# A change to a kernel

A Trainium2 kernel in Tile for eight cores. Each change is traced through the code before it is run; then its result is given, and at the end why.

## The inputs

From the reference program:

~~~python
kernel_name = 'mk_conv_preact_d2_conv_nchw256_7c378b'
~~~

The reference program's inputs, by name, type and shape, before any split over the cores:

~~~text
x: bfloat16 [2, 256, 64, 64]
L0_conv_gamma: bfloat16 [256]
L0_conv_beta: bfloat16 [256]
L0_conv_W_in: bfloat16 [1024, 256]
L0_conv_conv_w: bfloat16 [512, 1, 4]
L0_conv_conv_b: bfloat16 [512]
L0_conv_W_xp: bfloat16 [48, 512]
L0_conv_W_dt: bfloat16 [512, 16]
L0_conv_b_dt: bfloat16 [512]
L0_conv_A_log: bfloat16 [512, 16]
L0_conv_D: bfloat16 [512]
L0_conv_W_out: bfloat16 [256, 512]
L0_conv_W1: bfloat16 [1024, 256]
L0_conv_b1: bfloat16 [1024]
L0_conv_W2: bfloat16 [256, 1024]
L0_conv_b2: bfloat16 [256]
L1_conv_qkv_w: bfloat16 [768, 256]
L1_conv_qkv_b: bfloat16 [768]
~~~

## The kernel

This version passes the check below.

~~~python
from concourse import mybir
import concourse.bass as bass
F32 = mybir.dt.float32
BF = mybir.dt.bfloat16
ALU = mybir.AluOpType
AF = mybir.ActivationFunctionType
AX = mybir.AxisListType
G8 = [list(range(8))]
SC = 32 ** -0.5
LNEXP = "natural_log_exp_and_others"
def input_shard_spec():
    return {"L0_conv_A_log": (("core_a", "core_b", "hbm"), None)}
def kernel(tc, ins, outs):
    nc = tc.nc
    out = outs[0]
    x = ins["x"].rearrange("b c h w -> b c (h w)")
    W = {k[8:]: v for k, v in ins.items() if k != "x"}
    psp = nc.sync.partition_id()
    pact = nc.scalar.partition_id()
    pdve = nc.vector.partition_id()
    from contextlib import ExitStack
    es = ExitStack()
    with es:
        cp = es.enter_context(tc.sbuf_pool(name="const", bufs=1))
        wk = es.enter_context(tc.sbuf_pool(name="work", bufs=1))
        dp = es.enter_context(tc.tile_pool(name="dram", bufs=2, space=bass.MemoryType.DRAM))
        misc = es.enter_context(tc.psum_pool(name="misc", bufs=2))
        yps = es.enter_context(tc.psum_pool(name="yps", bufs=1))
        sps = es.enter_context(tc.psum_pool(name="sps", bufs=2))
        pvp = es.enter_context(tc.psum_pool(name="pvp", bufs=1))
        def mp():
            return misc.tile([128, 512], F32, name="mp", tag="mp")
        def bc(ap, shape):
            return ap.to_broadcast(shape)
        xs = [cp.tile([128, 2, 4, 131], BF, name=f"xs{b}") for b in range(2)]
        with nc.allow_non_contiguous_dma(reason="small"):
            for b in range(2):
                xb = x[b].rearrange("(ct p) t -> p ct t", p=128)
                nc.sync.dma_start(out=xs[b][:, :, 0, 3:131], in_=xb[:, :, bass.ds(psp * 128, 128)])
                nc.sync.dma_start(out=xs[b][:, :, 0, 0:3], in_=xb[:, :, bass.ds((psp * 128 + 4093) % 4096, 3)])
                for s in range(1, 4):
                    nc.sync.dma_start(out=xs[b][:, :, s, :], in_=xb[:, :, bass.ds(psp * 128 + (1024 * s - 3), 131)])
            win_n = wk.tile([128, 4, 256], BF, name="win_n", tag="dtb", bufs=5)
            nc.scalar.dma_start(out=win_n[:], in_=W["W_in"][0:512].rearrange("(p b) c -> p b c", b=4))
            wz_n = wk.tile([128, 4, 256], BF, name="wz_n", tag="dtb", bufs=5)
            nc.scalar.dma_start(out=wz_n[:], in_=W["W_in"][512:1024].rearrange("(p b) c -> p b c", b=4))
            cw_n = cp.tile([128, 4, 4], BF, name="cw_n")
            nc.scalar.dma_start(out=cw_n[:], in_=W["conv_w"].rearrange("(p b) o k -> p b (o k)", b=4))
            vecs = cp.tile([128, 3, 4], BF, name="vecs")
            for j, nm in enumerate(("conv_b", "b_dt", "D")):
                nc.scalar.dma_start(out=vecs[:, j, :], in_=W[nm].rearrange("(p b) -> p b", b=4))
            gb = cp.tile([128, 3, 2], BF, name="gb")
            for j, nm in enumerate(("gamma", "beta", "b2")):
                nc.scalar.dma_start(out=gb[:, j, :], in_=W[nm].rearrange("(ct p) -> p ct", p=128))
            wxp_n = wk.tile([48, 512], BF, name="wxp_n", tag="xy")
            nc.scalar.dma_start(out=wxp_n[:], in_=W["W_xp"][:, :])
            wdt_n = cp.tile([128, 4, 16], BF, name="wdt_n")
            nc.scalar.dma_start(out=wdt_n[:], in_=W["W_dt"].rearrange("(p b) r -> p b r", b=4))
            alog = cp.tile([128, 4, 2], BF, name="alog")
            for n in range(8):
                nc.scalar.dma_start(out=alog[16 * n:16 * n + 16], in_=W["A_log"].rearrange("(a b) (h n) -> n a b h", b=4, n=8)[n])
            wo_n = wk.tile([128, 2, 512], BF, name="wo_n", tag="dtb", bufs=5)
            nc.scalar.dma_start(out=wo_n[:], in_=W["W_out"].rearrange("(ct p) d -> p ct d", p=128))
            w1_n = wk.tile([128, 8, 256], BF, name="w1_n", tag="dtb", bufs=5)
            nc.scalar.dma_start(out=w1_n[:], in_=W["W1"].rearrange("(m p) c -> p m c", p=128))
            w2_n = wk.tile([128, 2, 1024], BF, name="w2_n", tag="dtb", bufs=5)
            nc.scalar.dma_start(out=w2_n[:], in_=W["W2"].rearrange("(ct p) h -> p ct h", p=128))
            b1row = cp.tile([1, 1024], BF, name="b1row")
            nc.scalar.dma_start(out=b1row[:], in_=W["b1"].rearrange("(o h) -> o h", o=1))
            wq_n = cp.tile([96, 256], BF, name="wq_n")
            bq = cp.tile([128, 3], BF, name="bq")
            nc.vector.memset(bq[:], 0.0)
            bv2 = W["qkv_b"].rearrange("(h o) -> h o", o=1)
            for z in range(3):
                nc.scalar.dma_start(out=wq_n[32 * z:32 * z + 32, :], in_=W["qkv_w"][bass.ds(pact * 32 + 256 * z, 32), :])
                for h in range(2):
                    nc.scalar.dma_start(out=bq[64 * h:64 * h + 32, z:z + 1], in_=bv2[bass.ds(pact * 32 + 256 * z, 32), :])
        ident = cp.tile([128, 128], BF, name="ident")
        nc.gpsimd.memset(ident[:], 1.0)
        nc.gpsimd.affine_select(out=ident[:], in_=ident[:], compare_op=ALU.is_equal, fill=0.0, base=0, pattern=[[-1, 128]], channel_multiplier=1)
        gmat = cp.tile([128, 16, 8], F32, name="gmat")
        nc.gpsimd.memset(gmat[:], 0.125)
        nc.gpsimd.affine_select(out=gmat[:], in_=gmat[:], compare_op=ALU.is_ge, fill=0.0, base=0, pattern=[[-8, 16], [0, 8]], channel_multiplier=1)
        nc.gpsimd.affine_select(out=gmat[:], in_=gmat[:], compare_op=ALU.is_ge, fill=0.0, base=7, pattern=[[8, 16], [0, 8]], channel_multiplier=-1)
        ones256 = cp.tile([128, 128], BF, name="ones256")
        nc.gpsimd.memset(ones256[:], 1.0 / 256.0)
        onerow = cp.tile([1, 128], BF, name="onerow")
        nc.gpsimd.memset(onerow[:], 1.0)
        eps = cp.tile([128, 1], F32, name="eps")
        nc.gpsimd.memset(eps[:], 1e-5)
        mk = cp.tile([128, 8], F32, name="mk")
        nc.gpsimd.memset(mk[:], 1.0)
        nc.gpsimd.memset(mk[:, 0:1], 0.0)
        sel = cp.tile([128, 4, 64], BF, name="sel")
        nc.gpsimd.memset(sel[:], 0.0)
        isum = ident[:].rearrange("p (n a) -> p a n", a=16)
        seln = cp.tile([128, 16], F32, name="seln")
        nc.vector.tensor_reduce(seln[:], isum, axis=AX.X, op=ALU.add)
        for b4 in range(4):
            nc.vector.tensor_copy(sel[:, b4, 16 * b4:16 * b4 + 16], seln[:])
        i2 = wk.tile([128, 2, 256], BF, name="i2", tag="hid")
        nc.gpsimd.memset(i2[:], 0.0)
        for ct in range(2):
            nc.vector.tensor_copy(i2[:, ct, 128 * ct:128 * ct + 128], ident[:])
        xsel = cp.tile([128, 2, 32], BF, name="xsel")
        nc.vector.tensor_copy(xsel[:], i2[:, :, bass.ds(pdve * 32, 32)])
        vf = cp.tile([128, 3, 4], F32, name="vf")
        nc.vector.tensor_copy(vf[:], vecs[:])
        gbf = cp.tile([128, 3, 2], F32, name="gbf")
        nc.vector.tensor_copy(gbf[:], gb[:])
        cwf = cp.tile([128, 16], F32, name="cwf")
        nc.vector.tensor_copy(cwf[:], cw_n[:].rearrange("p b k -> p (b k)"))
        bqf = cp.tile([128, 3], F32, name="bqf")
        nc.vector.tensor_copy(bqf[:], bq[:])
        st = cp.tile([128, 4, 2], F32, name="st")
        stf = cp.tile([128, 4, 2], F32, name="stf")
        for b in range(2):
            for ct in range(2):
                b6 = wk.tile([128, 6], F32, name="b6", tag="b6", bufs=4)
                nc.vector.bn_stats(out=b6[:], in_=xs[b][:, ct, :, 3:131])
                nc.vector.bn_aggr(out=st[:, 2 * b + ct, :], in_=b6[:])
        nc.vector.tensor_copy(stf[:, :, 0], st[:, :, 0])
        nc.vector.tensor_mul(stf[:, :, 1], st[:, :, 0], st[:, :, 0])
        nc.vector.tensor_add(stf[:, :, 1], stf[:, :, 1], st[:, :, 1])
        sta = cp.tile([128, 8, 8], F32, name="sta")
        with tc.collective(replica_groups=G8, shared_outs=[sta[:]], sems=1) as cc:
            inc = cc.remote_dma_broadcast_einops(sta[:], stf[:].rearrange("p a b -> p (a b)"), remote_sem=cc.sems[0], repeat="R p f -> S p R f")
            cc.wait_inc(cc.sems[0], inc, acquire=[sta[:]])
        nc.scalar.preload_act_table_set(LNEXP)
        aneg = cp.tile([128, 8], F32, name="aneg")
        nc.scalar.activation(aneg[:], alog[:].rearrange("p b h -> p (b h)"), AF.Exp)
        nc.vector.tensor_scalar(aneg[:], aneg[:], -1.0, None, ALU.mult)
        diag = wk.tile([128, 16, 128], BF, name="diag", tag="h", bufs=3)
        for j in range(16):
            nc.vector.tensor_scalar(diag[:, j, :], ident[:], cwf[:, j:j + 1], None, ALU.mult)
        wtap = cp.tile([128, 2, 4, 512], BF, name="wtap")
        for ct in range(2):
            for b4 in range(4):
                ps = mp()
                nc.tensor.matmul(ps[:], win_n[:, b4, ct * 128:ct * 128 + 128], diag[:, 4 * b4:4 * b4 + 4, :], start=True, stop=True)
                if b4 % 2:
                    nc.vector.tensor_copy(wtap[:, ct, b4, :], ps[:])
                else:
                    nc.scalar.copy(wtap[:, ct, b4, :], ps[:])
        wzT = cp.tile([128, 2, 4, 128], BF, name="wzT")
        for ct in range(2):
            ps = mp()
            for b4 in range(4):
                nc.tensor.matmul(ps[:, b4 * 128:b4 * 128 + 128], wz_n[:, b4, ct * 128:ct * 128 + 128], ident[:], start=True, stop=True)
            nc.vector.tensor_copy(wzT[:, ct].rearrange("p b q -> p (b q)"), ps[:])
        wdx = cp.tile([128, 4, 16], BF, name="wdx")
        wBC = cp.tile([128, 4, 32, 16], BF, name="wBC")
        ps = mp()
        psv = ps[:, 0:192].rearrange("p (b o) -> p b o", b=4)
        wxv = wxp_n[:].rearrange("o (p b) -> o b p", b=4)
        for b4 in range(4):
            nc.tensor.matmul(psv[:, b4, :], wxv[:, b4, :], ident[0:48, 0:48], start=True, stop=True)
        nc.vector.tensor_copy(wdx[:], psv[:, :, 0:16])
        nc.vector.tensor_copy(wBC[:], psv[:, :, 16:48].unsqueeze(3).to_broadcast([128, 4, 32, 16]))
        wdT = cp.tile([16, 4, 128], BF, name="wdT")
        ps = mp()
        for b4 in range(4):
            nc.tensor.matmul(ps[0:16, b4 * 128:b4 * 128 + 128], wdt_n[:, b4, :], ident[:], start=True, stop=True)
        nc.vector.tensor_copy(wdT[:].rearrange("r b p -> r (b p)"), ps[0:16, :])
        def gn(avg, k, nm):
            m = cp.tile([128, k], F32, name=nm + "m")
            v = cp.tile([128, k], F32, name=nm + "v")
            r = cp.tile([128, k], F32, name=nm + "r")
            nmr = cp.tile([128, k], F32, name=nm + "n")
            nc.vector.tensor_copy(m[:], avg[:, :, 0])
            nc.vector.tensor_mul(v[:], m[:], m[:])
            nc.vector.tensor_sub(v[:], avg[:, :, 1], v[:])
            nc.scalar.activation(v[:], v[:], AF.Ln, bias=eps[:])
            nc.scalar.activation(r[:], v[:], AF.Exp, scale=-0.5)
            nc.vector.scalar_tensor_tensor(nmr[:], m[:], -1.0, r[:], ALU.mult, ALU.mult)
            return m, r, nmr
        sred = cp.tile([128, 8], F32, name="sred")
        nc.vector.tensor_reduce(sred[:], sta[:].rearrange("p r f -> p f r"), axis=AX.X, op=ALU.add)
        ps = mp()
        nc.tensor.matmul(ps[:, 0:8], gmat[:].rearrange("p g e -> p (g e)"), sred[:], start=True, stop=True)
        avg1 = cp.tile([128, 4, 2], F32, name="avg1")
        nc.vector.tensor_scalar(avg1[:].rearrange("p a b -> p (a b)"), ps[:, 0:8], 0.125, None, ALU.mult)
        _, r1, nmr1 = gn(avg1, 4, "g1")
        st_b = [dict() for _ in range(2)]
        def pre(b):
            d = st_b[b]
            xg = wk.tile([128, 2, 524], BF, name=f"xg", tag="da", bufs=3)
            for ct in range(2):
                nc.vector.tensor_scalar(xg[:, ct, :], xs[b][:, ct].rearrange("p s i -> p (s i)"), r1[:, 2 * b + ct:2 * b + ct + 1], nmr1[:, 2 * b + ct:2 * b + ct + 1], ALU.mult, ALU.add)
            sq = wk.tile([128, 2, 524], BF, name="sq", tag="da", bufs=3)
            nc.vector.tensor_mul(sq[:], xg[:], xg[:])
            yn = cp.tile([128, 2, 4, 131], BF, name=f"yn{b}", tag="yn")
            d["yn"] = yn
            ynf = yn[:].rearrange("p c s i -> p c (s i)")
            for h in range(2):
                sl = slice(262 * h, 262 * h + 262)
                pm, pe = mp(), mp()
                for ct in range(2):
                    nc.tensor.matmul(pm[:, 0:262], ones256[:], xg[:, ct, sl], start=ct == 0, stop=ct == 1)
                for ct in range(2):
                    nc.tensor.matmul(pe[:, 0:262], ones256[:], sq[:, ct, sl], start=ct == 0, stop=ct == 1)
                va = wk.tile([128, 262], F32, name="va", tag="va")
                rs = wk.tile([128, 262], F32, name="rs", tag="rs")
                xc = wk.tile([128, 2, 262], F32, name="xc", tag="da", bufs=3)
                nc.scalar.activation(va[:], pm[:, 0:262], AF.Square)
                nc.vector.tensor_sub(va[:], pe[:, 0:262], va[:])
                nc.scalar.activation(va[:], va[:], AF.Ln, bias=eps[:])
                nc.scalar.activation(rs[:], va[:], AF.Exp, scale=-0.5)
                for ct in range(2):
                    nc.vector.tensor_sub(xc[:, ct], xg[:, ct, sl], pm[:, 0:262])
                nc.vector.tensor_mul(xc[:], xc[:], rs[:].unsqueeze(1).to_broadcast([128, 2, 262]))
                for ct in range(2):
                    nc.vector.tensor_scalar(ynf[:, ct, sl], xc[:, ct], gbf[:, 0, ct:ct + 1], gbf[:, 1, ct:ct + 1], ALU.mult, ALU.add)
            for ct in range(2):
                nc.vector.tensor_scalar(yn[:, ct, 0, 0:3], yn[:, ct, 0, 0:3], mk[:, bass.ds(pdve, 1)], None, ALU.mult)
            u = cp.tile([128, 4, 4, 128], BF, name=f"u{b}", tag="u")
            sz = cp.tile([128, 4, 4, 128], BF, name=f"sz{b}", tag="sz")
            d["sz"] = sz
            for b4 in range(4):
                ps = mp()
                pv = ps[:].rearrange("p (s i) -> p s i", s=4)
                n = 0
                for ct in range(2):
                    for k in range(4):
                        nc.tensor.matmul(pv, wtap[:, ct, b4, k * 128:k * 128 + 128], yn[:, ct, :, k:k + 128], start=n == 0, stop=n == 7)
                        n += 1
                nc.scalar.activation(u[:, b4], pv, AF.Silu, bias=vf[:, 0, b4:b4 + 1])
            for b4 in range(4):
                ps = mp()
                pv = ps[:].rearrange("p (s i) -> p s i", s=4)
                for ct in range(2):
                    nc.tensor.matmul(pv, wzT[:, ct, b4, :], yn[:, ct, :, 3:131], start=ct == 0, stop=ct == 1)
                nc.scalar.activation(sz[:, b4], pv, AF.Silu)
            ps = mp()
            for b4 in range(4):
                nc.tensor.matmul(ps[0:16, :], wdx[:, b4, :], u[:, b4].rearrange("p s i -> p (s i)"), start=b4 == 0, stop=b4 == 3)
            pdt = wk.tile([16, 512], BF, name="pdt", tag="t1")
            nc.vector.tensor_copy(pdt[:], ps[0:16, :])
            dd = wk.tile([128, 4, 8, 128], BF, name="dd", tag="dd")
            for b4 in range(4):
                ps = mp()
                nc.tensor.matmul(ps[:], wdT[:, b4, :], pdt[:], start=True, stop=True)
                nc.scalar.activation(dd[:, :, 2 * b4, :], ps[:].rearrange("p (s i) -> p s i", s=4), AF.Softplus, bias=vf[:, 1, b4:b4 + 1])
                nc.vector.tensor_mul(dd[:, :, 2 * b4 + 1, :], dd[:, :, 2 * b4, :], u[:, b4])
            d["dd"] = dd
            bct = wk.tile([128, 4, 4, 128], BF, name="bct", tag="bct")
            for j in range(4):
                ps = mp()
                for b4 in range(4):
                    nc.tensor.matmul(ps[:], wBC[:, b4, 8 * j:8 * j + 8, :].rearrange("p n a -> p (n a)"), u[:, b4].rearrange("p s i -> p (s i)"), start=b4 == 0, stop=b4 == 3)
                nc.vector.tensor_copy(bct[:, :, j, :], ps[:].rearrange("p (s i) -> p s i", s=4))
            d["bct"] = bct
            for b4 in range(4):
                nc.vector.tensor_scalar(u[:, b4], u[:, b4], vf[:, 2, b4:b4 + 1], None, ALU.mult)
            d["ud"] = u
            d["carry"] = cp.tile([128, 4, 2], BF, name=f"carry{b}")
            xa = cp.tile([128, 4, 8, 132], F32, name=f"xa{b}", tag="xa")
            d["xa"] = xa
        def exch(b, s):
            d = st_b[b]
            dtx = dp.tile([16, 8, 8, 128], BF, name="dtx", tag="dtx", bufs=2)
            bcr = wk.tile([128, 8, 4, 128], BF, name="bcr", tag="bcr", bufs=2)
            with tc.collective(replica_groups=G8, shared_outs=[dtx[:], bcr[:]], sems=2, stream=f"b{b}") as cc:
                i1 = cc.remote_dma_broadcast_einops(dtx[:], d["dd"][:, s], remote_sem=cc.sems[0], rearrange="R (S a) j i -> S a j R i")
                cc.wait_inc(cc.sems[0], i1, acquire=[dtx[:]])
                i2_ = cc.remote_dma_broadcast_einops(bcr[:], d["bct"][:, s].rearrange("p c i -> p (c i)"), remote_sem=cc.sems[1], repeat="R p f -> S p R f", strict_dest=False)
                cc.wait_inc(cc.sems[1], i2_, acquire=[bcr[:]])
            dl = []
            for b4 in range(4):
                t = wk.tile([128, 2, 1024], BF, name="dtb", tag="dtb", bufs=5)
                for n in range(8):
                    nc.sync.dma_start(out=t[16 * n:16 * n + 16].rearrange("p j t -> p (j t)"), in_=dtx[:, 2 * b4:2 * b4 + 2].rearrange("p j r i -> p (j r i)"))
                dl.append(t)
            d["bcr", s], d["dtb", s] = bcr, dl
        def scan(b, s):
            d = st_b[b]
            bcr, dtb = d["bcr", s], d["dtb", s]
            yp = yps.tile([128, 512], F32, name="yp", tag="yp")
            for b4 in range(4):
                h = wk.tile([128, 2, 1024], BF, name="h", tag="h", bufs=3)
                nc.vector.tensor_mul(h[:].rearrange("p h (r i) -> p h r i", r=8),
                                     dtb[b4][:, 1, :].rearrange("p (r i) -> p r i", r=8).unsqueeze(1).to_broadcast([128, 2, 8, 128]),
                                     bcr[:, :, 0:2, :].rearrange("p r h i -> p h r i"))
                for nh in range(2):
                    da = wk.tile([128, 1024], F32, name="da", tag="da", bufs=3)
                    nc.scalar.activation(da[:], dtb[b4][:, 0, :], AF.Exp, scale=aneg[:, 2 * b4 + nh:2 * b4 + nh + 1])
                    init = 0.0 if s == 0 else d["carry"][:, b4, nh:nh + 1]
                    nc.vector.tensor_tensor_scan(h[:, nh, :], da[:], h[:, nh, :], init, ALU.mult, ALU.add)
                if s < 3:
                    nc.gpsimd.tensor_copy(d["carry"][:, b4, :], h[:, :, 1023])
                hc = wk.tile([128, 2, 1024], BF, name="hc", tag="hc", bufs=2)
                nc.gpsimd.tensor_mul(hc[:].rearrange("p h (r i) -> p h r i", r=8), h[:].rearrange("p h (r i) -> p h r i", r=8),
                                     bcr[:, :, 2:4, :].rearrange("p r h i -> p h r i"))
                for nh in range(2):
                    for hf in range(2):
                        nc.tensor.matmul(yp[64 * hf:64 * hf + 64, :], sel[:, b4, :],
                                         hc[:, nh, :].rearrange("p (r i) -> p r i", r=8)[:, :, 64 * hf:64 * hf + 64],
                                         start=b4 == 0 and nh == 0, stop=b4 == 3 and nh == 1, skip_group_check=True)
            ys = wk.tile([128, 8, 64], BF, name="ys", tag="ys", bufs=1)
            nc.scalar.copy(ys[:].rearrange("p r i -> p (r i)"), yp[:])
            yt = wk.tile([128, 8, 64], BF, name="yt", tag="yt", bufs=1)
            with tc.collective(replica_groups=G8, shared_outs=[yt[:]], sems=1, stream=f"b{b}") as cc:
                i1 = cc.remote_dma_broadcast_einops(yt[:], ys[:], remote_sem=cc.sems[0], rearrange="R (j a) S i -> S (R a) j i", sizes={"a": 16})
                cc.wait_inc(cc.sems[0], i1, acquire=[yt[:]])
            d["yt", s] = yt
        def weights2():
            woT = cp.tile([128, 4, 256], BF, name="woT")
            wov = wo_n[:].rearrange("c ct (p b) -> c ct b p", b=4)
            for ct in range(2):
                ps = mp()
                for b4 in range(4):
                    nc.tensor.matmul(ps[:, b4 * 128:b4 * 128 + 128], wov[:, ct, b4, :], ident[:], start=True, stop=True)
                nc.scalar.copy(woT[:, :, ct * 128:ct * 128 + 128], ps[:].rearrange("p (b c) -> p b c", b=4))
            w1T = cp.tile([128, 2, 1024], BF, name="w1T")
            for ct in range(2):
                for g in range(2):
                    ps = mp()
                    for m in range(4):
                        nc.tensor.matmul(ps[:, m * 128:m * 128 + 128], w1_n[:, 4 * g + m, ct * 128:ct * 128 + 128], ident[:], start=True, stop=True)
                    nc.scalar.copy(w1T[:, ct, 512 * g:512 * g + 512], ps[:])
            w2T = cp.tile([128, 8, 256], BF, name="w2T")
            for ct in range(2):
                for g in range(2):
                    ps = mp()
                    for m in range(4):
                        nc.tensor.matmul(ps[:, m * 128:m * 128 + 128], w2_n[:, ct, (4 * g + m) * 128:(4 * g + m) * 128 + 128], ident[:], start=True, stop=True)
                    nc.scalar.copy(w2T[:, 4 * g:4 * g + 4, ct * 128:ct * 128 + 128], ps[:].rearrange("p (m c) -> p m c", m=4))
            wqt = cp.tile([128, 2, 3, 128], BF, name="wqt")
            nc.gpsimd.memset(wqt[:], 0.0)
            ps = mp()
            psv = ps[:, 0:192].rearrange("p (c o) -> p c o", c=2)
            for ct in range(2):
                nc.tensor.matmul(psv[:, ct, :], wq_n[:, ct * 128:ct * 128 + 128], ident[0:96, 0:96], start=True, stop=True)
            for ct in range(2):
                for h in range(2):
                    nc.scalar.copy(wqt[:, ct, :, 64 * h:64 * h + 32], psv[:, ct, :].rearrange("p (z o) -> p z o", z=3))
            return woT, w1T, w2T, wqt
        def post(b, s):
            d = st_b[b]
            yt, yn, xa = d["yt", s], d["yn"], d["xa"]
            t1 = wk.tile([128, 4, 128], BF, name="t1", tag="t1", bufs=1)
            for hf in range(2):
                nc.vector.tensor_add(t1[:, :, 64 * hf:64 * hf + 64], yt[:, 4 * hf:4 * hf + 4, :], d["ud"][:, :, s, 64 * hf:64 * hf + 64])
            ym = wk.tile([128, 4, 128], BF, name="ym", tag="ym", bufs=1)
            nc.vector.tensor_mul(ym[:], t1[:], d["sz"][:, :, s, :])
            ps = mp()
            for ct in range(2):
                for b4 in range(4):
                    nc.tensor.matmul(ps[:, ct * 128:ct * 128 + 128], woT[:, b4, ct * 128:ct * 128 + 128], ym[:, b4, :], start=b4 == 0, stop=b4 == 3)
            y2 = wk.tile([128, 2, 128], BF, name="y2", tag="y2", bufs=2)
            xy = wk.tile([128, 2, 128], F32, name="xy", tag="xy", bufs=1)
            nc.vector.tensor_add(xy[:], ps[:, 0:256].rearrange("p (c i) -> p c i", c=2), yn[:, :, s, 3:131])
            nc.vector.tensor_copy(y2[:], xy[:])
            for ct in range(2):
                nc.vector.scalar_tensor_tensor(xy[:, ct], xy[:, ct], gbf[:, 2, ct:ct + 1], xs[b][:, ct, s, 3:131], ALU.add, ALU.add)
            hid = wk.tile([128, 8, 128], BF, name="hid", tag="hid", bufs=1)
            for g in range(2):
                ps = mp()
                for m in range(4):
                    o = ps[:, m * 128:m * 128 + 128]
                    mm = 4 * g + m
                    for ct in range(2):
                        nc.tensor.matmul(o, w1T[:, ct, mm * 128:mm * 128 + 128], y2[:, ct, :], start=ct == 0, stop=False)
                    nc.tensor.matmul(o, b1row[:, mm * 128:mm * 128 + 128], onerow[:], start=False, stop=True)
                nc.scalar.activation(hid[:, 4 * g:4 * g + 4, :].rearrange("p m i -> p (m i)"), ps[:], AF.Gelu)
            ps = mp()
            for ct in range(2):
                for m in range(8):
                    nc.tensor.matmul(ps[:, ct * 128:ct * 128 + 128], w2T[:, m, ct * 128:ct * 128 + 128], hid[:, m, :], start=m == 0, stop=m == 7)
            pay32t = wk.tile([128, 132], F32, name="pay", tag="pay", bufs=2)
            pay = pay32t[:, 0:128].bitcast(BF)
            nc.vector.tensor_add(pay[:, 0:256], ps[:, 0:256], xy[:].rearrange("p c i -> p (c i)"))
            pst = wk.tile([128, 2, 2], F32, name="pst", tag="pst", bufs=2)
            pay32 = pay32t[:, 128:132].rearrange("p (c k) -> p c k", c=2)
            for ct in range(2):
                b6 = wk.tile([128, 6], F32, name="b6", tag="b6", bufs=4)
                nc.vector.bn_stats(out=b6[:], in_=pay[:, ct * 128:ct * 128 + 128])
                nc.vector.bn_aggr(out=pst[:, ct, :], in_=b6[:])
            nc.vector.tensor_copy(pay32[:, :, 0], pst[:, :, 0])
            nc.vector.tensor_mul(pst[:, :, 0], pst[:, :, 0], pst[:, :, 0])
            nc.vector.tensor_add(pay32[:, :, 1], pst[:, :, 0], pst[:, :, 1])
            with tc.collective(replica_groups=G8, shared_outs=[xa[:, s]], sems=1, stream=f"b{b}") as cc:
                i1 = cc.remote_dma_broadcast_einops(xa[:, s], pay32t[:], remote_sem=cc.sems[0], repeat="R p f -> S p R f")
                cc.wait_inc(cc.sems[0], i1, acquire=[xa[:, s]])
        vts = []
        def prep(b):
            d = st_b[b]
            xa = d["xa"]
            sr = cp.tile([128, 4], F32, name=f"sr{b}")
            x32 = xa[:].rearrange("p s r f -> p (s r) f")[:, :, 128:132]
            nc.vector.tensor_reduce(sr[:], x32.rearrange("p q f -> p f q"), axis=AX.X, op=ALU.add)
            ps = mp()
            nc.tensor.matmul(ps[:, 0:4], gmat[:].rearrange("p g e -> p (g e)"), sr[:], start=True, stop=True)
            avg = cp.tile([128, 2, 2], F32, name=f"avg{b}")
            nc.vector.tensor_scalar(avg[:].rearrange("p a b -> p (a b)"), ps[:, 0:4], 1.0 / 32.0, None, ALU.mult)
            m, r, _ = gn(avg, 2, f"g2{b}")
            mh = cp.tile([128, 2, 2], BF, name=f"mh{b}")
            nc.vector.tensor_copy(mh[:, :, 0], m[:])
            nc.vector.tensor_sub(mh[:, :, 1], m[:], mh[:, :, 0])
            ws = cp.tile([128, 2, 384], BF, name=f"ws{b}")
            for ct in range(2):
                nc.vector.tensor_scalar(ws[:, ct, :], wqt[:, ct].rearrange("p z o -> p (z o)"), r[:, ct:ct + 1], None, ALU.mult)
            ps = mp()
            for z in range(3):
                for ct in range(2):
                    nc.tensor.matmul(ps[:, 2 * z:2 * z + 2], ws[:, ct, 128 * z:128 * z + 128], mh[:, ct, :], start=ct == 0, stop=ct == 1)
            bz = cp.tile([128, 3], F32, name=f"bz{b}")
            pz = ps[:, 0:6].rearrange("p (z k) -> p z k", k=2)
            nc.vector.tensor_sub(bz[:], bqf[:], pz[:, :, 0])
            nc.vector.tensor_sub(bz[:], bz[:], pz[:, :, 1])
            d["bz"] = bz
            xb = [xa[:, s, :, 0:128].bitcast(BF) for s in range(4)]
            qr = cp.tile([128, 4, 512], BF, name=f"qr{b}")
            xo = cp.tile([128, 4, 512], BF, name=f"xo{b}")
            kr = cp.tile([128, 4096], BF, name=f"kr{b}")
            vt = cp.tile([128, 32, 64], BF, name=f"vt{b}")
            nc.gpsimd.memset(vt[:, :, 32:64], 1.0)
            for c in range(8):
                s, hf = c // 2, c % 2
                ps = mp()
                for ct in range(2):
                    nc.tensor.matmul(ps[:].rearrange("p (r i) -> p r i", r=4), ws[:, ct, 128:256], xb[s][:, 4 * hf:4 * hf + 4, 128 * ct:128 * ct + 128], start=ct == 0, stop=ct == 1)
                nc.scalar.activation(kr[:, 512 * c:512 * c + 512], ps[:], AF.Identity, bias=bz[:, 1:2])
                if hf == 0:
                    ps = mp()
                    xp = mp()
                    for h in range(2):
                        for ct in range(2):
                            nc.tensor.matmul(ps[64 * h:64 * h + 64].rearrange("p (r i) -> p r i", r=4), ws[:, ct, 64 * h:64 * h + 64], xb[s][:, 4 * h:4 * h + 4, 128 * ct:128 * ct + 128], start=ct == 0, stop=ct == 1, skip_group_check=True)
                        for ct in range(2):
                            nc.tensor.matmul(xp[64 * h:64 * h + 32].rearrange("p (r i) -> p r i", r=4), xsel[:, ct, :], xb[s][:, 4 * h:4 * h + 4, 128 * ct:128 * ct + 128], start=ct == 0, stop=ct == 1, skip_group_check=True)
                    nc.vector.tensor_scalar(qr[:, s, :], ps[:], bz[:, 0:1], None, ALU.add)
                    for h in range(2):
                        nc.vector.tensor_scalar(xo[64 * h:64 * h + 32, s, :], xp[64 * h:64 * h + 32, :], bz[64 * h:64 * h + 32, 2:3], None, ALU.add)
                if c % 4 == 3:
                    g = c // 4
                    ps = mp()
                    for j in range(16):
                        jj = 16 * g + j
                        for ct in range(2):
                            nc.tensor.matmul(ps[:, 32 * j:32 * j + 32], xb[jj // 8][:, jj % 8, 128 * ct:128 * ct + 128], ws[:, ct, 256:288], start=ct == 0, stop=ct == 1)
                    nc.scalar.copy(vt[:, 16 * g:16 * g + 16, 0:32], ps[:].rearrange("p (j o) -> p j o", j=16))
            d["qr"], d["kr"], d["vt"], d["xo"] = qr, kr, vt, xo
        def attn(b, blk):
            d = st_b[b]
            qr, kr, vt, xo = d["qr"], d["kr"], d["vt"], d["xo"]
            pv = pvp.tile([128, 512], F32, name="pv", tag="pv")
            for j in range(32):
                sp = sps.tile([128, 1024], F32, name="sp", tag="sp")
                for h in range(2):
                    nc.tensor.matmul(sp[:, 512 * h:512 * h + 512], kr[64 * h:64 * h + 34, 128 * j:128 * j + 128], qr[64 * h:64 * h + 34, blk, :], start=True, stop=True)
                pe = wk.tile([128, 1024], BF, name="pe", tag="pe", bufs=3)
                nc.scalar.activation(pe[:], sp[:], AF.Exp, scale=SC)
                for h in range(2):
                    nc.tensor.matmul(pv[64 * h:64 * h + 64, :], vt[:, j, :], pe[:, 512 * h:512 * h + 512], start=j == 0, stop=j == 31, skip_group_check=True)
            with tc.high_priority():
                rr = wk.tile([128, 512], F32, name="rr", tag="rr", bufs=1)
                fo = wk.tile([32, 1024], BF, name="fo", tag="fo", bufs=1)
                nc.vector.reciprocal(rr[:], pv[:])
                for h in range(2):
                    nc.vector.tensor_mul(rr[64 * h:64 * h + 32, :], pv[64 * h:64 * h + 32, :], rr[64 * h + 32:64 * h + 64, :])
                    nc.vector.tensor_add(fo[:, 512 * h:512 * h + 512], rr[64 * h:64 * h + 32, :], xo[64 * h:64 * h + 32, blk, :])
                fa = dp.tile([32, 8, 1024], BF, name="fa", tag="fa", bufs=2)
                with tc.collective(replica_groups=G8, shared_outs=[fa[:]], sems=1, stream="out") as cc:
                    i1 = cc.remote_dma_broadcast_einops(fa[:], fo[:], remote_sem=cc.sems[0], repeat="R p f -> S p R f")
                    cc.wait_inc(cc.sems[0], i1, acquire=[fa[:]])
                nc.sync.dma_start(out=out[b].rearrange("(r c) h w -> c r (h w)", c=32)[:, :, 1024 * blk:1024 * blk + 1024], in_=fa[:])
        pre(0)
        exch(0, 0)
        exch(0, 1)
        woT, w1T, w2T, wqt = weights2()
        scan(0, 0)
        exch(0, 2)
        scan(0, 1)
        post(0, 0)
        exch(0, 3)
        scan(0, 2)
        post(0, 1)
        scan(0, 3)
        post(0, 2)
        post(0, 3)
        prep(0)
        pre(1)
        for s in range(4):
            exch(1, s)
            scan(1, s)
            if s:
                post(1, s - 1)
        post(1, 3)
        prep(1)
        for b in range(2):
            for blk in range(4):
                attn(b, blk)
~~~

## The check

Each version is built for the chip and then run in the instruction-level simulator with its race detector on. The run must end, and the outputs must be finite and agree with the reference within bounds. A version can fail by a data race, a semaphore race, a deadlock, NaN or inf, wrong values, a read of memory that it has not written, or a refusal by the build. The simulator fills memory that was never written with NaN and refuses most reads of bytes that still belong to an earlier tile. Tile gives a tile its slot at its first write; tiles of one tag take their slots in the order in which the code first writes them, while other ready work may be reordered; a deadlock over slots is found when the kernel is built.

## Change 1, to the kernel above

~~~diff
--- before.py
+++ after.py
@@ -7,6 +7,7 @@
 AX = mybir.AxisListType
 G8 = [list(range(8))]
 SC = 32 ** -0.5
+ENGS = (mybir.EngineType.PE, mybir.EngineType.Activation, mybir.EngineType.DVE)
 LNEXP = "natural_log_exp_and_others"
 def input_shard_spec():
     return {"L0_conv_A_log": (("core_a", "core_b", "hbm"), None)}
@@ -70,6 +71,8 @@
             wq_n = cp.tile([96, 256], BF, name="wq_n")
             bq = cp.tile([128, 3], BF, name="bq")
             nc.vector.memset(bq[:], 0.0)
+            for h in range(2):
+                nc.vector.memset(bq[64 * h + 32:64 * h + 34, 1:2], 1.0)
             bv2 = W["qkv_b"].rearrange("(h o) -> h o", o=1)
             for z in range(3):
                 nc.scalar.dma_start(out=wq_n[32 * z:32 * z + 32, :], in_=W["qkv_w"][bass.ds(pact * 32 + 256 * z, 32), :])
@@ -86,6 +89,8 @@
         nc.gpsimd.memset(ones256[:], 1.0 / 256.0)
         onerow = cp.tile([1, 128], BF, name="onerow")
         nc.gpsimd.memset(onerow[:], 1.0)
+        onecol = cp.tile([128, 1], BF, name="onecol")
+        nc.gpsimd.memset(onecol[:], 1.0)
         eps = cp.tile([128, 1], F32, name="eps")
         nc.gpsimd.memset(eps[:], 1e-5)
         mk = cp.tile([128, 8], F32, name="mk")
@@ -441,10 +446,51 @@
                             nc.tensor.matmul(ps[:, 32 * j:32 * j + 32], xb[jj // 8][:, jj % 8, 128 * ct:128 * ct + 128], ws[:, ct, 256:288], start=ct == 0, stop=ct == 1)
                     nc.scalar.copy(vt[:, 16 * g:16 * g + 16, 0:32], ps[:].rearrange("p (j o) -> p j o", j=16))
             d["qr"], d["kr"], d["vt"], d["xo"] = qr, kr, vt, xo
-        def attn(b, blk):
-            d = st_b[b]
-            qr, kr, vt, xo = d["qr"], d["kr"], d["vt"], d["xo"]
-            pv = pvp.tile([128, 512], F32, name="pv", tag="pv")
+            guard(b)
+        def guard(b):
+            d = st_b[b]
+            ps = mp()
+            sq = wk.tile([128, 4096], BF, name="sqk", tag="dd")
+            nc.vector.tensor_mul(sq[0:32, :], d["kr"][0:32, :], d["kr"][0:32, :])
+            for j in range(32):
+                nc.tensor.matmul(ps[:, 32 + j:33 + j], sq[0:32, 128 * j:128 * j + 128], onecol[0:32, :], start=True, stop=True)
+            sq = wk.tile([128, 4096], BF, name="sqq", tag="dd")
+            qf = d["qr"][:].rearrange("p b t -> p (b t)")
+            nc.vector.tensor_mul(sq[:, 0:2048], qf, qf)
+            for h in range(2):
+                for j in range(16):
+                    nc.tensor.matmul(ps[:, 16 * h + j:16 * h + j + 1], sq[64 * h:64 * h + 32, 128 * j:128 * j + 128], onecol[64 * h:64 * h + 32, :], start=True, stop=True)
+            mx = cp.tile([128, 2], BF, name="gmx", tag="gmx")
+            nc.vector.tensor_reduce(mx[:], ps[:, 0:64].rearrange("p (z j) -> p z j", z=2), axis=AX.X, op=ALU.max)
+            for z in range(2):
+                nc.tensor.matmul(ps[0:1, 128 + 128 * z:256 + 128 * z], mx[:, z:z + 1], ident[:], start=True, stop=True)
+            m2 = cp.tile([1, 2], F32, name="gm2", tag="gm2")
+            nc.vector.tensor_reduce(m2[:], ps[0:1, 128:384].rearrange("p (z j) -> p z j", z=2), axis=AX.X, op=ALU.max)
+            fl = cp.tile([1, 1], mybir.dt.int32, name="gfl", tag="gfl")
+            nc.vector.tensor_scalar(fl[:], m2[:, 0:1], m2[:, 1:2], (50.0 / SC) ** 2, ALU.mult, ALU.is_ge)
+            d["flag"] = nc.values_load(fl[0:1, 0:1], min_val=0, max_val=1, engines=ENGS)
+        def true_max(b):
+            d = st_b[b]
+            qr, kr = d["qr"], d["kr"]
+            for t in range(32):
+                h, blk, c = t % 2, t // 8, (t // 2) % 4
+                mm = wk.tile([128, 8], F32, name="mm", tag="fo", bufs=1)
+                for g in range(8):
+                    sp = sps.tile([128, 1024], F32, name="sp", tag="sp")
+                    nc.tensor.matmul(sp[:, 0:512], qr[64 * h:64 * h + 32, blk, 128 * c:128 * c + 128], kr[64 * h:64 * h + 32, 512 * g:512 * g + 512], start=True, stop=True)
+                    nc.vector.tensor_reduce(mm[:, g:g + 1], sp[:, 0:512], axis=AX.X, op=ALU.max)
+                m1 = wk.tile([128, 1], F32, name="m1", tag="pst", bufs=2)
+                nc.vector.tensor_reduce(m1[:], mm[:], axis=AX.X, op=ALU.max)
+                hl = wk.tile([128, 34], BF, name="hl", tag="y2", bufs=2)
+                nc.vector.memset(hl[:], 0.0)
+                nc.vector.tensor_scalar(hl[:, 32:33], m1[:], -1.0, None, ALU.mult)
+                nc.vector.scalar_tensor_tensor(hl[:, 33:34], m1[:], -1.0, hl[:, 32:33], ALU.mult, ALU.subtract)
+                ps = sps.tile([128, 1024], F32, name="sp", tag="sp")
+                nc.tensor.matmul(ps[64 * h:64 * h + 34, 0:128], hl[:], ident[:], start=True, stop=True)
+                nc.vector.tensor_copy(qr[64 * h + 32:64 * h + 34, blk, 128 * c:128 * c + 128], ps[64 * h + 32:64 * h + 34, 0:128])
+        def steps(b, blk, pv):
+            d = st_b[b]
+            qr, kr, vt = d["qr"], d["kr"], d["vt"]
             for j in range(32):
                 sp = sps.tile([128, 1024], F32, name="sp", tag="sp")
                 for h in range(2):
@@ -453,6 +499,15 @@
                 nc.scalar.activation(pe[:], sp[:], AF.Exp, scale=SC)
                 for h in range(2):
                     nc.tensor.matmul(pv[64 * h:64 * h + 64, :], vt[:, j, :], pe[:, 512 * h:512 * h + 512], start=j == 0, stop=j == 31, skip_group_check=True)
+        def attn(b, blk):
+            d = st_b[b]
+            xo = d["xo"]
+            pv = pvp.tile([128, 512], F32, name="pv", tag="pv")
+            steps(b, blk, pv)
+            if blk == 0:
+                with tc.If(d["flag"] > 0):
+                    true_max(b)
+                    steps(b, blk, pv)
             with tc.high_priority():
                 rr = wk.tile([128, 512], F32, name="rr", tag="rr", bufs=1)
                 fo = wk.tile([32, 1024], BF, name="fo", tag="fo", bufs=1)
~~~

### Trace

1. Hunks in order.
- `ENGS` names PE, Activation and DVE.
- Two memsets put 1.0 in `bq[64h+32:64h+34, 1:2]`.
- `onecol` is a new [128,1] BF tile of ones.
- `prep` now ends in `guard(b)`. It uses one `mp()` bank, two tiles of tag "dd" (bufs 1), the new tags "gmx", "gm2" and "gfl", and a register load.
- `true_max(b)` is new. It uses tags "fo", "pst", "y2" and "sp", and rewrites rows 32, 33, 96 and 97 of `qr`.
- `attn` is split into `steps` and a remainder. For `blk == 0` an `If` runs `true_max` and `steps` again into the same `pv`.

2. Does the 1.0 in `bq` disturb the scores? The memsets hit partitions 32-33 and 96-97 of column 1. The DMAs write `bq[64 * h:64 * h + 32, z:z + 1]`, rows 0-31 and 64-95, so the bytes are disjoint. The whole-tile memset precedes on the same engine and overlaps, which Tile orders. `wqt` is zeroed except columns 64h..64h+31, so rows 32-33 of the K projection and of `pz` are 0, and `bz[32:34,1]` = 1. The `Identity` activation then makes `kr` rows 32, 33, 96 and 97 equal 1. The matching `qr` rows are 0 + `bz[:,0]` = 0. The 34-row product therefore gains 1·0 twice, and scores stay the same until `true_max` changes `qr`.

3. Tag "dd": is there a slot cycle? The old tile is [128,4,8,128] BF, 8192 bytes; `sqk` and `sqq` are [128,4096] BF, also 8192. First writes run in the order dd(0), sqk(0), sqq(0), dd(1), sqk(1), sqq(1). The last readers of dd(0) are the sends in `exch(0, 3)`, traced before `prep(0)`. The readers of sqk are 32 matmuls placed before sqq's write. No tile waits on a later one.

4. Are all bytes of `sq` written before they are read? The K part writes `sq[0:32, :]` and the matmuls take `sq[0:32, 128j:128j+128]` for j = 0..31. The Q part writes all partitions of columns 0:2048; j = 15 reads 1920:2048. Rows 34-63 of `qr` come from a full 128-row `tensor_scalar`, so they are written too. `onecol` is memset whole.

5. Output columns in the guard bank. K: `ps[:, 32 + j:33 + j]`, columns 32..63. Q: `ps[:, 16 * h + j:16 * h + j + 1]`, columns 0..15 for h=0 and 16..31 for h=1. The reduce takes 0:64 as z=2, j=32, all written. Each matmul has `start=True, stop=True`, so clearing the bank's bits harms no open sum.

6. Which rows of the array does each of these use? The K matmuls and the Q matmuls at h=0 have operands on partitions 0-31. At h=1 the operands are `sq[64:96, ...]` and `onecol[64:96, :]`, so K=32 on row tile 64. All have M=128 and write the one bank of `ps`, all four quadrants. First trip: h=0, j=0 writes column 0 from row tile 0. Last of h=0: j=15 writes column 15 from row tile 0. Next in the code: h=1, j=0 writes column 16 of the same bank from row tile 64.

7. Is anything ordering that pair beyond PE queue order? The outputs are disjoint columns, there is no reader between them, and both read the already complete `sq`. Their row groups 0 and 64 are disjoint, so the array may run them together; the Trainium skill's "TensorE: Matmul & The Clock Gate" gives about 4 ns between starts for such tiles. Its PSUM page states that different row tiles may not access one PSUM bank at the same time, that software must synchronise them, and that such writes into one bank × quadrant collide, with silently wrong sums at one or two columns. Tile gives two TensorE instructions queue order only, and excepts exactly this case from its bank safety. No line puts another engine's wait between j=15 of h=0 and j=0 of h=1. This is a PSUM bank conflict. It sits on an unconditional path, in `prep(0)`, outside any `If`.

8. Does the old code mix row tiles in a bank likewise? In `steps`, K rows 0-33 and 64-97 write `sp[:, 512h:512h+512]`; 512 fp32 is 2 KiB, so h=0 and h=1 take separate banks. In `post`, `b1row` has K=1 at row 0 beside K=128 matmuls, which cover row group 0 as well, so those are not disjoint tiles. The finding is new with `guard`.

9. Rest of `guard`. `mx[:, z:z+1]` as stationary gives [1,128] into `ps[0:1, 128:256]` and `256:384`, inside 512 columns, after DVE's reduce through `mx`. That reduce is a max into BF, with no sum, so rounding barely shifts the threshold. `fl` is int32 in SBUF and the register load names the three engines used inside the `If`. The Trainium skill does not say anything of that load.

10. `true_max` covers t=0 (h 0, blk 0, c 0), t=17 (h 1, blk 2, c 0) and t=31 (h 1, blk 3, c 3), hence all 32 pieces. Each g takes a fresh `sp` tile, and alternating h falls in different tiles, whose slot reuse waits on a DVE reduce. `mm` gets all 8 columns before its reduce. `hl` is memset, then columns 32 and 33 hold -max and its residue. Its transposed rows land at partitions 64h+32..33, multiples of 32. Small tiles fit their tags: `mm` 32 of 2048 bytes, `hl` 68 of 512, `m1` 4 of 16.

11. Redoing only block 0 looks incomplete, but blocks 1-3 run `steps` afterwards with the altered `qr`, so their values follow. The second `steps` restarts `pv` with `start=j == 0`, discarding the first pass.

12. Weighing: the certain candidate is step 7, two row tiles writing one bank with nothing but queue order between them, met in `prep(0)` before attention. Slots, values and the conditional path otherwise hold. The doubt left is whether the detector judges one-column matmuls as overlapping. The forecast is a PSUM bank conflict reported as a data race.

Verdict before the run: it fails with a data race (chance of passing: 27 in 100).

### Result

The version failed with a data race.

~~~text
concourse.bass_interp.WorkerRaceCondition: Worker process crashed during simulation: 1 (exit code 1), 2 (exit code 1), 3 (exit code 1), 4 (exit code 1), 5 (exit code 1), 6 (exit code 1), 7 (exit code 1), 8 (exit code 1)
Worker 1 raised bass_rust.PsumBankConflict: PSUM bank conflict (core 0): PE WRITE(mp_1526) and the earlier PE WRITE(mp_1526) both use PSUM bank 1, partitions 0-31, and nothing orders them: the earlier instruction is PE instruction #1210 and engine PE is only synchronized with PE instructions through #1162. PSUM collision: two Tensor Engine matmuls from different row tiles (stationary operands at SBUF partitions 0 and 64, tiling mode 32x128) write the same PSUM bank quadrant (partitions 0-127 and 0-127) without ordering. The PE array runs different row tiles of one tiling mode concurrently; on  [cut]
Prior Instruction I-1578 :  PE Matmult out=[dt.float32@mp_1526_set+15:[[512, 128], [1, 1]]] in=[dt.bfloat16@onecol_192_set:[[1, 32], [1, 1]], dt.bfloat16@sqq_1561_set+1920:[[4096, 32], [1, 128]]] start_tensor_calc=True stop_tensor_calc=True tile_size=(32, 128) tile_position=(0, 0) ldweights=False  layer=timed_kernel
Current Instruction I-1579 :  PE Matmult out=[dt.float32@mp_1526_set+16:[[512, 128], [1, 1]]] in=[dt.bfloat16@onecol_192_set+64:[[1, 32], [1, 1]], dt.bfloat16@sqq_1561_set+262144:[[4096, 32], [1, 128]]] start_tensor_calc=True stop_tensor_calc=True tile_size=(32, 128) tile_position=(64, 0) ldweights=False  layer=timed_kernel
Prior Instruction Traceback:
File "kernel.py", line 537, in kernel
prep(0)
File "kernel.py", line 449, in prep
guard(b)
File "kernel.py", line 462, in guard
nc.tensor.matmul(ps[:, 16 * h + j:16 * h + j + 1], sq[64 * h:64 * h + 32, 128 * j:128 * j + 128], onecol[64 * h:64 * h + 32, :], start=True, stop=True)
~~~

## Trying a fix

Steps 6 and 7 found this: instructions I-1578 (`h` 0, `j` 15, `mp_1526` column 15, tile position (0, 0)) and I-1579 (`h` 1, `j` 0, column 16, position (64, 0)) share PSUM bank 1 with only queue order. Both halves need one row tile.

~~~diff
--- before.py
+++ after.py
@@ -90,6 +90,8 @@
         onerow = cp.tile([1, 128], BF, name="onerow")
         nc.gpsimd.memset(onerow[:], 1.0)
-        onecol = cp.tile([128, 1], BF, name="onecol")
-        nc.gpsimd.memset(onecol[:], 1.0)
+        onecol = cp.tile([128, 2], BF, name="onecol")
+        nc.vector.memset(onecol[:], 0.0)
+        for h in range(2):
+            nc.vector.memset(onecol[64 * h:64 * h + 64, h:h + 1], 1.0)
         eps = cp.tile([128, 1], F32, name="eps")
         nc.gpsimd.memset(eps[:], 1e-5)
@@ -454,5 +456,5 @@
             nc.vector.tensor_mul(sq[0:32, :], d["kr"][0:32, :], d["kr"][0:32, :])
             for j in range(32):
-                nc.tensor.matmul(ps[:, 32 + j:33 + j], sq[0:32, 128 * j:128 * j + 128], onecol[0:32, :], start=True, stop=True)
+                nc.tensor.matmul(ps[:, 32 + j:33 + j], sq[0:32, 128 * j:128 * j + 128], onecol[0:32, 0:1], start=True, stop=True)
             sq = wk.tile([128, 4096], BF, name="sqq", tag="dd")
             qf = d["qr"][:].rearrange("p b t -> p (b t)")
@@ -460,5 +462,5 @@
             for h in range(2):
                 for j in range(16):
-                    nc.tensor.matmul(ps[:, 16 * h + j:16 * h + j + 1], sq[64 * h:64 * h + 32, 128 * j:128 * j + 128], onecol[64 * h:64 * h + 32, :], start=True, stop=True)
+                    nc.tensor.matmul(ps[:, 16 * h + j:16 * h + j + 1], sq[:, 128 * j:128 * j + 128], onecol[:, h:h + 1], start=True, stop=True)
             mx = cp.tile([128, 2], BF, name="gmx", tag="gmx")
             nc.vector.tensor_reduce(mx[:], ps[:, 0:64].rearrange("p (z j) -> p z j", z=2), axis=AX.X, op=ALU.max)
~~~

Every Q matmul now spans all 128 rows, and the 0/1 columns of `onecol` pick the half. Rows 32-63 and 96-127 of `qr` are finite zeros, so the sums stay the same. The K matmuls keep rows 0-31 beside full-height ones, the mix `post` already has in one bank with `b1row`. The remaining risk is a fault that the early stop hid, in the register load, the `If` or its second `steps`. Chance of passing: 77 in 100.

The patched version passed the check.

The patched version passed the check; it was not run on a chip. The patch cures the fault: both values of `h` now use all 128 rows, with the products and the threshold unchanged. "Both halves need one row tile" is too strict: a bank for each, or a wait between them on another engine that has itself waited for the first half's matmuls, would also separate them. The `onecol` hunks were tested only together.

## Why change 1 failed

The rule that decides the case stands in the message and in the Trainium skill's page "PSUM — Partial Sum Buffer": different row tiles may not access one bank at the same time, and software must order them. Before the change the loop in `attn`, which the change moves into `steps`, gave each `h` its own 2 KiB half of `sp`, and `guard` did not exist. A chip could be harmed too: for two row tiles writing one bank and quadrant the skill reports silently wrong sums at one or two fp32 columns per matmul, the width used here.

The trace in hindsight. The forecast was right, by the true cause. Steps 6 and 7 decided it: they name the very pair reported. The result settles step 12's doubt whether one-column matmuls are caught. Step 8 names `steps` for the old code, where that loop still stood in `attn`; its finding on the banks holds. Step 9's open point on the register load and step 10's reading of `true_max` are not settled by the failing run, which crashed in `guard`; the patched version passed with those lines unchanged, though whether its flag ever took the `If` is not shown.

To carry over. When a change adds matmuls with K below 128 whose operands start at partitions that put them in different row tiles, list the PSUM bank and quadrant of each output: disjoint columns of one bank quadrant do not separate two row tiles of one tiling mode, and TensorE queue order does not either.
